# A change to a kernel

A Trainium2 kernel in raw Bass. Each change is traced through the code before it is run; then its result is given, and at the end why.

## The inputs

From the reference program:

~~~python
kernel_name = 'mk_gnn_preln_d2_gnn_r8_d529f2'
~~~

The reference program's inputs, by name, type and shape:

~~~text
x: float32 [6250, 512]
src: int32 [100000]
dst: int32 [100000]
L0_gnn_W: float32 [8, 512, 64]
L0_gnn_att_w: float32 [8, 128]
L1_gnn_norm1_g: float32 [512]
L1_gnn_norm1_b: float32 [512]
L1_gnn_norm2_g: float32 [512]
L1_gnn_norm2_b: float32 [512]
L1_gnn_W_conv: float32 [512, 512]
L1_gnn_b_conv: float32 [512]
L1_gnn_Wq: float32 [512, 512]
L1_gnn_Wk: float32 [512, 512]
L1_gnn_Wv: float32 [512, 512]
L1_gnn_Wo: float32 [512, 512]
L1_gnn_proj: float32 [256, 64]
~~~

## The kernel

This version passes the check below. Parts that the changes do not touch are left out, as marked.

~~~python
from contextlib import ExitStack
import concourse.bass as bass
from concourse import mybir
P = 128
F32 = mybir.dt.float32
BF16 = mybir.dt.bfloat16
I32 = mybir.dt.int32
I16 = mybir.dt.int16
ALU = mybir.AluOpType
ACT = mybir.ActivationFunctionType
AX_X = mybir.AxisListType.X
N = 6250
E = 100000
D = 512
KD = D // P
H, O = 8, 64
TILES = (N + P - 1) // P
LAST = N - (TILES - 1) * P
HO = O + 1
ACC_W = H * HO
# ... lines 21 to 25 left out
COLS = 1024
# ... lines 27 to 38 left out
PAD_SPAN = COLS // 4
assert N <= PAD_MINOR and 2 * (P - 1) + PAD_SPAN <= min(N, 1 << 10) and PAD_COLS <= PAD_SPAN
AD_W = 14 * D
assert EDGE_ROWS * EDGE_COLS == E and 2 * PAD_COLS >= LOT - 1 and 2 * TILES <= P and P * COLS == 1 << ALL_BITS
SB = COLS // P
LOTS = SB // 2
# ... lines 45 to 48 left out
CH = 2 * SB
# ... lines 50 to 55 left out
M = 256
# ... lines 57 to 61 left out
        self.sem, self.names, self.n = sem, list(names), 0
        self.at = {name: i + 1 for i, name in enumerate(self.names)}
        assert len(self.at) == len(self.names)
    def done(self, instruction, name):
        assert self.names[self.n] == name, (self.names[self.n], name)
        self.n += 1
        instruction.then_inc(self.sem, 1)
    def wait(self, engine, name):
        engine.wait_ge(self.sem, self.at[name])
def build(nc, x, src, dst, W0, att_w, norm1_g, norm1_b, norm2_g, norm2_b, W_conv, b_conv, Wq, Wk, Wv, Wo, proj, out):
    with ExitStack() as ctx:
# ... lines 73 to 76 left out
        def sem(name):
            return ctx.enter_context(nc.semaphore(name))
        v, s, g, pet = nc.vector, nc.scalar, nc.gpsimd, nc.tensor
# ... lines 80 to 83 left out
        x1_table = nc.dram_tensor("x1_table", (TILES * P, D), F32).ap()
        h1_table = nc.dram_tensor("h1_table", (TILES * P, D), F32).ap()
        acc = sb("acc", [P, TILES, ACC_W], F32)
        big = sb("big", [P, BIG_W], F32)
        minorA = sb("minorA", [P, SB, P], I16)
        minorB = sb("minorB", [P, SB, P], I16)
        nodeB = sb("nodeB", [P, SB, P], BF16)
        tables = sb("tables", [P, 2, LOTS, P], I32)
        tileA = tables[0:1, 0, :, :].rearrange("p a r -> p (a r)").rearrange("p (r a) -> p r a", a=LOTS)
        onehot = sb("onehot", [P, 2, SB, P], F32)
        onehotT0 = sb("onehotT0", [P, COLS], BF16)
# ... lines 95 to 98 left out
        def load_tiles(engine, table, row, first=0):
# ... lines 100 to 108 left out
        pad_keys = sb("pad_keys", [P, PAD_SPAN], I32)
        ones = sb("ones", [P, H], F32)
# ... lines 111 to 122 left out
        stat = sb("stat", [P, 4, TILES], F32)
# ... lines 124 to 130 left out
        small = sb("small", [P, 96], F32)
# ... lines 132 to 134 left out
        rows2_flat = part_of(SB * D, SB // 2 * D)
        ad_flat = part_of(SB * D + SB // 2 * D, AD_W)
        keys_flat = part_of(SB * D + SB // 2 * D + AD_W, 2 * COLS)
        wk_flat = part_of(SB * D + SB // 2 * D + AD_W + 2 * COLS, 2 * COLS)
        rows = rows_flat.rearrange("p (a b) -> p a b", b=D)
# ... lines 140 to 174 left out
        psA = pb("psA", [P, COLS], F32)
        psB = pb("psB", [P, COLS], F32)
        psCD = pb("psCD", [P, 3 * 512], F32)
        psC, psD = psCD[:, 0:COLS], psCD[:, COLS:3 * 512]
# ... lines 179 to 210 left out
        for flat, at in spaces.values():
# ... lines 212 to 218 left out
        dve_link = sem("dve_link")
# ... lines 220 to 244 left out
        hold = sem("hold")
        look_ready = sem("look_ready")
        done = sem("done")
        DENSE_PAIRS = TILES // 2
        CROSSINGS = 2 * (ALL_BITS - ROW_BITS)
        class Sort:
            def __init__(self, name, bufs, ps, copied, own_stages):
                self.bufs, self.ps, self.copied = bufs, ps, copied
                self.step, self.turned = sem("sort_step" + name), sem("turned" + name)
# ... lines 254 to 309 left out
        head_cols = acc_flat.rearrange("p (t h w) -> p t h w", t=TILES, w=HO)
# ... lines 311 to 324 left out
        x_in = [sem(f"x_in{q}") for q in range(4)]
        x_last = sem("x_last")
        zeroed = sem("zeroed")
        normed = sem("normed")
        moments = sem("moments")
        x1_ready = sem("x1_ready")
        x1_stored = sem("x1_stored")
        var1_ready = sem("var1_ready")
        rstd1_ready = sem("rstd1_ready")
        h1_ready = sem("h1_ready")
        h1_stored = [sem(f"h1_stored{q}") for q in range(4)]
        den_ready = sem("den_ready")
# ... lines 337 to 353 stand in the diff
        mean1, var1, dif1 = (keyX[:, 512 + 64 * n:512 + 64 * n + TILES] for n in range(3))
        def load_nodes(sp, r, q):
            sp.dma_start(nodes_all[:, q, :], slot_nodes[r, :].broadcast_to([P, COLS])).then_inc(row_loaded[q], 16)
        def load_masks(sp, b):
            sp.dma_start(breaks[:, b.k, 0:P], mask_table[bass.ds(b(P, 0), P), :]).then_inc(masks_in[b.k], 16)
            sp.dma_start(chunk_marks[0:H, b.k, :, :], chunk_table[:, bass.ds(b(CH, 0), CH)].unsqueeze(0)
                         .broadcast_to([H, 2, CH])).then_inc(masks_in[b.k], 16)
        def layer0_sync(sp):
            sp.wait_ge(slots_stored, 16 * (1 + H + 2))
            sp.wait_ge(look_ready, 1)
            for q in range(2):
                load_nodes(sp, slice(q, q + 1), q)
            for n in range(2):
                load_masks(sp, batch(n))
            def next_nodes(b, q):
                sp.wait_ge(onehotT_ready, b(2, q + 1))
                load_nodes(sp, bass.ds(b(2, q + 2), 1), q)
# ... lines 371 to 377 left out
            with sp.Fori(0, BATCHES // 2 - 1) as i:
# ... lines 379 to 386 left out
                sp.wait_ge(masks_in[k], 32 * ((BATCHES + 1 - k) // 2))
            sp.wait_ge(lot_added, ADD_CREDIT + ROWS * LOTS)
            for q in range(4):
# ... lines 390 to 414 stand in the diff
                for q in range(2):
                    pool.wait_ge(idx2, b(2, q + 1))
                    if under_sort and q == 1:
                        pool.wait_ge(sortB_done, 1)
                    for a in range(LOTS):
                        pool.wait_ge(lot_ps, b(LB, q * LOTS + a + 1))
                        pool.sem_inc(hold, 1)
                        for u in (2 * a, 2 * a + 1):
                            g.indirect_dma_start(ring[:, b.k, q * SB + u, :], None, feat_table,
                                                 bass.IndirectOffsetOnAxis(ap=idx[:, 2 * b.k + q, u:u + 1], axis=0)).then_inc(rows_arrived[b.k], 16)
# ... lines 425 to 427 left out
            with pool.Fori(1, BATCHES // 2) as i:
# ... lines 429 to 432 left out
            def scale_sums(t):
                row = head_cols[:, bass.ds(t, 1), :, 0:O].rearrange("p a h o -> p (a h) o")
                g.tensor_tensor(row, row, maxd[:, bass.ds(t, 1), :].rearrange("p a h -> p (a h)").unsqueeze(2)
                                .broadcast_to([P, H, O]), ALU.mult).then_inc(x_scaled, 1)
# ... lines 437 to 439 left out
        def layer0_scalar(act, link, links):
            def put_indices(minor_t, r, q, signal):
                s.copy(idx[:, q, :], minor_t[:, :, bass.ds(r, 1)].rearrange("p b a -> p (b a)")).then_inc(signal, 1)
# ... lines 443 to 447 left out
            def keep_onehot(b, q):
                act.wait_ge(turned_ps, b(2, q + 1))
                s.copy(onehot[:, q, :, :].rearrange("p b n -> p (b n)"), onehot_ps).then_inc(onehot_ready, 1)
# ... lines 451 to 465 left out
            def feed(b, this=None):
# ... lines 467 to 470 left out
                act.sem_inc(hold, 1)
                wait_count(act, weights_turned, b(1, 0))
                s.copy(dst_logit.rearrange("p (c h) -> p c h", h=H), ring[:, b.k, :, ACC_W:ROW_W]).then_inc(dst_kept, 1)
                act.wait_ge(logit_done, b(1, 1))
                s.copy(logit, logit_ps).then_inc(logit_kept, 1)
                keep_onehot(b, 0)
                for q in range(2):
                    put_indices(minorA, b(2, 4 + q), 2 * b.k + q, idx2)
# ... lines 479 to 487 left out
            for r in range(4):
                put_indices(minorA, r, r, idx2)
            keep_parts(batch(0))
            feed(batch(0))
            with act.Fori(0, BATCHES // 2) as i:
                for c in range(2):
# ... lines 494 to 547 stand in the diff
                dve.wait_ge(row_loaded[q], b(16, 16))
                wait_count(dve, turned_ps, b(2, q - 1))
                v.tensor_scalar(onehotT[q], nodes_all[:, q, :], iota_col[:, 0:1], None,
# ... lines 551 to 567 left out
            def carry_runs(b):
                continues, passes = chunk_marks[0:H, b.k, 0, :], chunk_marks[0:H, b.k, 1, :]
                now, last = running[0:H, b.k, :], running[0:H, 1 - b.k, CH:CH + 1]
                v.tensor_copy(now[:, 0:1], last).then_inc(carry_step, 1)
# ... lines 572 to 583 left out
            def find_tops(b):
# ... lines 585 to 596 left out
                v.tensor_tensor(drop[0:H, :], carry[0:H, 0:1], top[0:H, 0:1], ALU.subtract).then_inc(top_step, 1)
                after(6)
                v.tensor_tensor(top, logit, top, ALU.subtract).then_inc(top_step, 1)
            def make_factors(b):
                dve.wait_ge(factor_done, b(1, 1))
                v.scalar_tensor_tensor(factors[0:H, :], ident[0:H, 0:H], factor[0:H, 0:1], ident[0:H, 0:H],
                                       ALU.mult, ALU.subtract).then_inc(factors_ready, 1)
            def rescale(b, tile):
                dve.wait_ge(lot_added, b(LB, ADD_CREDIT))
                row = head_cols[:, bass.ds(tile, 1), :, :].rearrange("p a h w -> p (a h) w")
# ... lines 607 to 654 left out
            dve.sem_inc(lot_added, ADD_CREDIT)
# ... lines 656 to 659 left out
            with dve.Fori(0, BATCHES // 2) as i:
                for c in range(2):
                    pass_batch(Batch(i, c), Batch(i, c + 1))
            pass_batch(batch(BATCHES - 1), None)
            dve.wait_ge(lot_added, ADD_CREDIT + ROWS * LOTS)
# ... lines 665 to 739 stand in the diff
                pe.wait_ge(onehotT_ready, b(2, q + 1))
                if q == 0:
                    wait_count(pe, parts_kept, b(1, 0))
                    wait_count(pe, logit_kept, b(1, 0))
                for u in range(SB):
                    ins = pet.matmul(look_ps_of[:, q, u, :, :].rearrange("p n h -> p (n h)"),
                                     onehotT[q][:, u * P:(u + 1) * P],
                                     look[:, bass.ds(tiles[u // 2], 1), :, :].rearrange("p a n h -> p (a n h)"),
# ... lines 748 to 820 left out
            with pe.Fori(0, BATCHES // 2) as i:
# ... lines 822 to 827 left out
        Wc_s = blocks(ad_flat[:, 0:KD * D])
        Wq_s = blocks(ad_flat[:, 4 * D:8 * D])
        Wk_s = blocks(ad_flat[:, 8 * D:12 * D])
# ... lines 831 to 837 stand in the diff
        def scratch(width):
            at[0] += width
            assert at[0] <= TILES * ACC_W
            return acc_flat[:, at[0] - width:at[0]]
        attnT = scratch(KD * MAXN).rearrange("p (k n) -> p k n", k=KD)
        hT = rows2_flat[:, 2 * D:2 * D + KD * MAXN].rearrange("p (k n) -> p k n", k=KD)
        qT = nodes_all[:, :, :].rearrange("p q c -> p (q c)").bitcast(F32).rearrange("p (j n) -> p j n", j=KD)
# ... lines 845 to 847 left out
        uk = scratch(H * NT * M).rearrange("p (h t m) -> p h t m", h=H, t=NT)
# ... lines 849 to 873 left out
        SPE = Steps(sem("att_pe"), ["hT", "projT", "qT", "kT", "v0", "v1", "diag"] + [f"uk{h}" for h in hs] +
                    ["kmT", "kmB", "uq0", "uq1", "kv0"] +
                    [n for h in hs for n in [f"qfT{h}"] + ([f"uq{h + 2}"] if h < H - 2 else []) +
                     ([f"kv{h + 1}"] if h < H - 1 else []) + [f"at{h}"]] + ["aT", "wo", "last"])
        SACT = Steps(sem("att_act"), ["hT", "projT", "qT", "kT", "sq"] + [f"uk{h}" for h in hs] + [f"ek{h}" for h in hs] +
                     ["eq0", "eq1"] + [n for h in hs for n in [f"qfT{h}"] + ([f"eq{h + 2}"] if h < H - 2 else [])] +
                     ["aT", "wo"])
        SDVE = Steps(sem("att_dve"), ["ones", "v0", "v1", "diag", "sel", "ones_mat"] + [f"mk{h}" for h in range(4)] +
                     ["sums"] + [f"mk{h}" for h in range(4, H)] +
# ... lines 883 to 886 left out
                      [f"zd{h}", f"zr{h}", f"at{h}"]] + ["hat0", "hat1"])
        colsum = stat[:, 1, 0:8]
        vecs = alphas[:, :, :].rearrange("p t c -> p (t c)")
# ... lines 890 to 896 stand in the diff
        SHIFT_ROW = 9
        bn1_shift = sem("bn1_shift")
        bn1_ps = sem("bn1_ps")
        acc_cleared = sem("acc_cleared")
        rows_l1 = row_bufs((rows_flat, 4), (ad_flat[:, 6 * D:], 4), (rows2_flat, 2), (wk_flat, 2))
# ... lines 902 to 915 left out
        def lot1_sums(r, b):
            return (psA[:, 0:D], psA[:, D:2 * D], psB[:, 0:D], psB[:, D:2 * D], psD, psE[:, :])[(r.c * SB + b) % SUMS1]
# ... lines 918 to 975 left out
        x1_in = [sem(f"x1_in{n}") for n in range(AHEAD - 8)] + row_loaded + masks_in + x_in
# ... lines 977 to 982 left out
        scale_ps2, shift_ps2 = psB[:, 0:D], psB[:, D:2 * D]
        scale2, shift2, mean2, var2, sd2, g2c, b2c = (vecs[:, 28 + KD * n:28 + KD * (n + 1)] for n in range(7))
        spread2 = [ad_flat[:, (6 + n) * D:(7 + n) * D] for n in range(2)]
# ... lines 986 to 991 left out
        def wait_h1_stored(engine):
            for q in range(4):
                engine.wait_ge(h1_stored[q], 16 * (QUADS + (q == 0)))
        def load_attention(sp):
            for w, place in ((Wq, Wq_s), (Wk, Wk_s), (Wv, Wv_s)):
                sp.dma_start(place, w_by_block(w)).then_inc(Wqkv_loaded, 16)
            for u in range(2):
                sp.dma_start(proj_s[:, :, u, :], proj.rearrange("(t p) d -> p t d", p=P)).then_inc(proj_loaded, 16)
# ... lines 1000 to 1009 stand in the diff
            SPE.wait(sp, "wo")
            for vector, place in ((norm2_g, g2c), (norm2_b, b2c)):
                sp.dma_start(place, vector.rearrange("(k p) -> p k", p=P), allow_slow_non_contiguous=True).then_inc(g2_loaded, 16)
            sp.wait_ge(lot1_added, ADD1_CREDIT + ROWS1 * SB)
            for q in range(2):
                sp.dma_start(h_in[:, q, :], h1_table[q * P:(q + 1) * P, :]).then_inc(hc_in[q], 16)
            def load_x1(t):
                sp.dma_start(x1_places[t % AHEAD], x1_table[t * P:(t + 1) * P, :]).then_inc(x1_in[t % AHEAD], 16)
            for t in range(AHEAD):
                load_x1(t)
            with sp.Fori(0, DENSE_PAIRS - 1) as i:
                for q in range(2):
                    sp.wait_ge(y_ready, i * 2 + (q + 1))
                    sp.dma_start(h_in[:, q, :], h1_table[bass.ds(i * (2 * P) + (2 + q) * P, P), :]).then_inc(hc_in[q], 16)
            sp.wait_ge(y_ready, TILES - 2)
            sp.dma_start(h_in[:, 0, :], h1_table[(TILES - 1) * P:TILES * P, :]).then_inc(hc_in[0], 16)
# ... lines 1026 to 1034 left out
            for q in range(4):
                sp.wait_ge(out_stored[q], 16 * (QUADS + (q == 0)))
        def layer1_gpsimd(pool):
            pool.wait_ge(h1_ready, SCRATCH // ACC_W)
            pool.wait_ge(hA_ready, NT)
# ... lines 1040 to 1052 stand in the diff
                    for b in range(4 * hf, 4 * hf + 4):
                        g.indirect_dma_start(rows_l1[LOTS * r.place + b // 2][:, b % 2 * D:(b % 2 + 1) * D], None, h1_table,
                                             bass.IndirectOffsetOnAxis(ap=idx[:, r.place, b:b + 1], axis=0)).then_inc(h_arrived[r.place][hf], 16)
            for c in range(CYCLE):
                gather_row(Row(None, c))
            with pool.Fori(1, ROWS1 // CYCLE) as i:
# ... lines 1059 to 1066 left out
            def add_y(t, q, n=P):
                y = acc[0:n, bass.ds(t, 1), 0:D].rearrange("p a d -> p (a d)")
                g.tensor_tensor(ysum[0:n, :], ysum[0:n, :], y, ALU.add).then_inc(y_summed, 1)
                g.tensor_tensor(ysum2[0:n, :], ysum2[0:n, :], ysq[0:n, q, :], ALU.add).then_inc(y_summed, 1)
            with pool.Fori(0, DENSE_PAIRS) as i:
                for q in range(2):
                    pool.wait_ge(y_kept, i * 2 + (q + 1))
                    pool.sem_inc(hold, 1)
                    add_y(i * 2 + q, q)
                    pool.wait_ge(y_summed, i * 4 + (2 * q + 2))
                    pool.sem_inc(hold, 1)
# ... lines 1078 to 1086 left out
        def layer1_scalar(act, link, links, put_indices):
# ... lines 1088 to 1090 left out
            act.wait_ge(x1_stored, 16 * TILES)
            for h in hs:
                if h == 5:
                    act.wait_ge(bn1_step, 4)
                    s.activation(sd_c, var_c, ACT.Sqrt, bias=small[:, 0:1]).then_inc(bn1_sd, 1)
                SPE.wait(act, f"uk{h}")
                done(s.copy(uk[:, h, :, :].rearrange("p t m -> p (t m)"), (psA, psB)[h // 2 % 2][:, h % 2 * 512:h % 2 * 512 + 512]), f"uk{h}")
            SDVE.wait(act, "bk")
            SACT.wait(act, f"uk{H - 1}")
# ... lines 1100 to 1103 left out
            def exp_q(h):
                SDVE.wait(act, f"bq{h}")
                if h >= 2:
                    SPE.wait(act, f"qfT{h - 2}")
# ... lines 1108 to 1113 left out
            for h in hs:
                SPE.wait(act, f"qfT{h}")
                if h >= 2:
                    SPE.wait(act, f"at{h - 2}")
# ... lines 1118 to 1120 left out
            SPE.wait(act, "aT")
            done(s.copy(attnT.rearrange("p k n -> p (k n)"), psA[:, :]), "aT")
            SPE.wait(act, "wo")
            done(s.copy(hattn.rearrange("p t d -> p (t d)"), psB[:, :]), "wo")
            def next_indices(r):
                for u in range(2):
                    act.wait_ge(h_arrived[r.place][u], r.turn(64, 64))
                act.sem_inc(hold, 1)
                put_indices(minorB, r(1, RING1), r.place, idx3)
                act.wait_ge(counted1, r(1, 1))
                s.copy(counts[:, bass.ds(r(SB, 0), SB)], counts_ps).then_inc(counts_kept, 1)
            act.sem_inc(counts_kept, 1)
            each_row(act, 0, next_indices)
            act.wait_ge(deg_step, DEG_AT["countsT_ps"])
            s.copy(countsT[:, 0:(BLOCKS1 - 1) * P], countsT_ps[:, 0:(BLOCKS1 - 1) * P]).then_inc(deg_step, 1)
# ... lines 1136 to 1138 left out
            def turn_out(t, q, first=False):
# ... lines 1140 to 1142 left out
                s.copy(aggT[:, q, :], psC[:, q * 512:(q + 1) * 512]).then_inc(aggT_ready, 1)
            def keep_y(t, q, first=False):
                act.wait_ge(y_ready, t + 1)
                act.sem_inc(hold, 1)
                if not first:
                    act.wait_ge(y_summed, t * 2 - 2)
                s.activation(ysq[:, q, :], acc[:, bass.ds(t, 1), 0:D].rearrange("p a d -> p (a d)"),
                             ACT.Square).then_inc(y_kept, 1)
# ... lines 1151 to 1161 left out
            s.activation(sd2, var2, ACT.Sqrt, bias=small[:, 0:1]).then_inc(bn2_sd, 1)
        def layer1_vector(dve, link, links):
            done = SDVE.done
            dve.wait_ge(x1_stored, 16 * TILES)
            done(v.memset(values, 1.0), "ones")
            SDVE.wait(dve, "ones")
            for t, ps in enumerate((psD, psE)):
                SPE.wait(dve, f"v{t}")
                done(v.tensor_copy(values[:, t, :, 0:DH], ps[:, :].rearrange("p (h d) -> p h d", h=H)), f"v{t}")
            SPE.wait(dve, "diag")
# ... lines 1172 to 1176 left out
            def max_k(h):
                SACT.wait(dve, f"uk{h}")
                done(v.tensor_reduce(mxk[:, h:h + 1], uk[:, h, :, :].rearrange("p t m -> p (t m)"), AX_X, ALU.max), f"mk{h}")
            k = [0]
            def step(ins, wait=True):
# ... lines 1182 to 1187 left out
            dve.wait_ge(colsum_ps, 1)
            done(v.tensor_copy(colsum, psC[:, 0:8]), "sums")
            dve.wait_ge(vec_loaded, 32)
            SDVE.wait(dve, "sums")
# ... lines 1192 to 1201 left out
            v.tensor_copy(shift_wide, shift_c.unsqueeze(2).broadcast_to([P, KD, P])).then_inc(bn1_shift, 1)
            for h in range(5, H):
                max_k(h)
            SPE.wait(dve, "kmT")
# ... lines 1206 to 1208 left out
            SPE.wait(dve, "kmB")
# ... lines 1210 to 1212 left out
            def max_q(h):
                SPE.wait(dve, f"uq{h}")
# ... lines 1215 to 1219 left out
            def shift_k(h):
                SACT.wait(dve, f"ek{h}")
                done(v.tensor_scalar(uk[:, h, :, :], uk[:, h, :, :], M ** -0.5, KEPS, ALU.mult, ALU.add), f"kf{h}")
            def keep_kv(h):
                SPE.wait(dve, f"kv{h}")
                if h >= 2:
                    SPE.wait(dve, f"at{h - 2}")
# ... lines 1227 to 1232 left out
            def shift_q(h):
                SACT.wait(dve, f"eq{h}")
# ... lines 1235 to 1239 left out
            for h in hs:
# ... lines 1241 to 1247 left out
                SPE.wait(dve, f"at{h}")
# ... lines 1249 to 1257 left out
            dve.sem_inc(lot1_added, ADD1_CREDIT - 1)
# ... lines 1259 to 1266 left out
            SPE.wait(dve, "aT")
# ... lines 1268 to 1274 left out
            SPE.wait(dve, "wo")
            step(v.memset(acc_flat[:, SCRATCH:SCRATCH + KD * MAXN], 0.0))
            SPE.wait(dve, "last")
            step(v.memset(acc_flat[:, SELECT_AT:], 0.0))
            SACT.wait(dve, "wo")
# ... lines 1280 to 1282 left out
            dve.sem_inc(lot1_added, 1)
# ... lines 1284 to 1301 left out
            def average(t, q, first=False):
                if not first:
                    dve.wait_ge(aggT_ps, t - 1)
                v.tensor_scalar(aggn[:, q, :], acc[:, bass.ds(t, 1), 0:D].rearrange("p a d -> p (a d)"),
                                rdeg[:, bass.ds(t, 1)], None, ALU.mult).then_inc(aggn_ready, 1)
# ... lines 1307 to 1320 left out
            for t in range(NT):
                average(t + 2, t)
                link(make_y(t, t, 16, True))
                v.tensor_tensor(acc[:, t, 0:D], acc[:, t, 0:D], hattn[:, t, :], ALU.add).then_inc(y_ready, 1)
# ... lines 1325 to 1353 left out
            step2(v.tensor_tensor(shift2, b2c, shift2, ALU.subtract))
            on_diagonals(shift2, 1)
            dve.wait_ge(spread2_ps, 2)
            def finish(t, q, first=False):
                if not first:
                    dve.wait_ge(out_ready, t - 3)
                v.tensor_tensor(tbuf[:, q, :], acc[:, bass.ds(t, 1), 0:D].rearrange("p a d -> p (a d)"), scale_ps2,
# ... lines 1361 to 1365 left out
            with dve.Fori(1, QUADS) as i:
                for q in range(4):
                    finish(i * 4 + q, q)
            finish(TILES - 1, 0)
# ... lines 1370 to 1375 stand in the diff
                    ins = pet.transpose(psC[:, k * MAXN + t * P:k * MAXN + (t + 1) * P], hA[:, t, k * P:(k + 1) * P], ident)
            done(ins, "hT")
            pe.wait_ge(proj_loaded, 32)
# ... lines 1379 to 1384 stand in the diff
                if name == "kT":
                    SACT.wait(pe, "qT")
                for j in range(KD):
# ... lines 1388 to 1399 stand in the diff
                    for t in range(NT):
                        c = 512 + n * 16 + 4 * j + t
                        at = j * MAXN + t * P
# ... lines 1403 to 1409 stand in the diff
                j, o = h // 2, DH * (h % 2)
                for t in range(NT):
                    ins = pet.matmul(half_bank(h)[:, t * M:(t + 1) * M], tT[o:o + DH, j, t * P:(t + 1) * P],
                                     projT[o:o + DH, :], start=True, stop=True)
                done(ins, f"{name}{h}")
# ... lines 1415 to 1423 stand in the diff
            pe.wait_ge(bn1_shift, 1)
            pe.wait_ge(Wc_loaded, 16)
            SDVE.wait(pe, "v1")
            for k in range(KD):
                ins = pet.matmul(psE[:, :], shift_wide[:, k, :], Wc_s[:, k, :], start=(k == 0), stop=(k == KD - 1))
            ins.then_inc(bn1_ps, 1)
            SDVE.wait(pe, f"mk{H - 1}")
            done(pet.transpose(psC[0:H, 0:P], mxk, ident), "kmT")
            SDVE.wait(pe, "kmd")
            done(pet.matmul(psC[:, 512:512 + H], ones_mat[0:H, :], kmd[0:H, :], start=True, stop=True), "kmB")
            SACT.wait(pe, f"uk{H - 1}")
# ... lines 1435 to 1443 left out
            features(qT, 0, "uq")
            features(qT, 1, "uq")
            sum_kv(0)
            for h in hs:
                SDVE.wait(pe, f"qf{h}")
                if h >= 2:
                    SACT.wait(pe, f"qfT{h - 2}")
# ... lines 1451 to 1457 left out
                if h < H - 2:
                    if h + 2 >= 4:
                        SACT.wait(pe, f"eq{h - 2}")
# ... lines 1461 to 1463 left out
                SACT.wait(pe, f"qfT{h}")
# ... lines 1465 to 1476 left out
            SACT.wait(pe, f"eq{H - 1}")
# ... lines 1478 to 1481 left out
            SACT.wait(pe, "aT")
# ... lines 1483 to 1492 left out
            SACT.wait(pe, "wo")
# ... lines 1494 to 1549 left out
            for n, row in enumerate((scale_ps2, shift_ps2)):
                pe.wait_ge(diag2_ready, (n + 1) * KD)
                pet.matmul(row, ones_mat, spread2[n], start=True, stop=True).then_inc(spread2_ps, 1)
        N_CONST = 11
        @block.sync
        def _(sp):
# ... lines 1556 to 1568 left out
            sp.dma_start(acc[0:LAST, TILES - 1, 0:D], x[(TILES - 1) * P:N, :]).then_inc(x_loaded[2], 16)
            with sp.Fori(0, DENSE_PAIRS) as i:
                for q in range(2):
                    sp.wait_ge(feat_ready, i * 2 + (q + 1))
                    sp.dma_start(feat_table[bass.ds(i * (2 * P) + q * P, P), :], fbuf[:, q, :]).then_inc(feat_stored[q], 16)
# ... lines 1574 to 1610 left out
        def _(act):
            links = [0]
            def link(ins):
                links[0] += 1
                ins.then_inc(act_link, 1)
                act.wait_ge(act_link, links[0])
            act.wait_ge(consts, N_CONST)
            def statistics(function, column):
                for t in range(TILES):
                    if t in (0, 12, 24):
                        act.wait_ge(x_loaded[t // 12], 48 if t == 24 else 16)
                    if t >= 2:
                        act.wait_ge(act_link, links[0] - 1)
                    s.activation(junk[:, t % 2, :], acc[:, t, 0:D], function,
                                 accum_out=stat[:, column, t:t + 1]).then_inc(act_link, 1)
                    links[0] += 1
                act.wait_ge(act_link, links[0])
            statistics(ACT.Identity, 0)
            link(s.mul(stat[:, 1, :], stat[:, 0, :], -1.0 / D))
            for t in range(TILES):
                if t >= 2:
                    act.wait_ge(act_link, links[0] - 1)
                s.activation(junk[:, t % 2, :], acc[:, t, 0:D], ACT.Square, bias=stat[:, 1, t:t + 1],
                             accum_out=stat[:, 2, t:t + 1]).then_inc(act_link, 1)
                links[0] += 1
            act.wait_ge(act_link, links[0])
            s.activation(stat[:, 3, :], stat[:, 2, :], ACT.Sqrt, scale=1.0 / D, bias=small[:, 0:1]).then_inc(var_ready, 1)
            act.wait_ge(rstd_ready, 1)
            def make_h(t, q):
                s.activation(hbuf[:, q, :], acc[:, bass.ds(t, 1), 0:D].rearrange("p a d -> p (a d)"), ACT.Relu,
                             scale=stat[:, 3, bass.ds(t, 1)], bias=stat[:, 1, bass.ds(t, 1)]).then_inc(h_ready, 1)
            def copy_hT(t, q, first=False):
# ... lines 1643 to 1645 left out
                s.copy(hTbuf[:, q, :], psC[:, 0:D]).then_inc(hT_ready, 1)
# ... lines 1647 to 1662 left out
            def flip(srt, n):
                step, at = srt.plan[n]
                act.wait_ge(srt.step, step - 1)
                s.activation(srt.bufs[:, at, :], srt.bufs[:, at ^ 1, :], ACT.Identity,
                             scale=signs[:, n // 2 + 1:n // 2 + 2]).then_inc(srt.step, 1)
# ... lines 1668 to 1694 left out
        def _(dve):
            links = [0]
            def link(ins):
                links[0] += 1
                ins.then_inc(dve_link, 1)
                dve.wait_ge(dve_link, links[0])
# ... lines 1701 to 1808 left out
            def sort_both(first, last, begin=0, end=ROW_BITS):
                for m in range(first, last + 1):
                    for j in list(range(m - 1, -1, -1))[begin:end]:
                        dve.wait_ge(sortA.step, sortA.steps)
                        source, target = (both_keys[:, :, at * COLS:(at + 1) * COLS].rearrange(
# ... lines 1814 to 1937 left out
        def _(pe):
            pe.wait_ge(consts, N_CONST)
            def cross(srt, n):
                step, at = srt.plan[n]
# ... lines 1942 to 2031 left out
~~~

## The check

Each version is built for the chip and then run in the instruction-level simulator with its race detector on. The run must end, and the outputs must be finite and agree with the reference within bounds. A version can fail by a data race, a semaphore race, a deadlock, NaN or inf, wrong values, a read of memory that it has not written, or a refusal by the build. The simulator fills memory that was never written with NaN and refuses most reads of bytes that still belong to an earlier tile.

## Change 1, to the kernel above

~~~diff
--- before.py
+++ after.py
@@ -337,17 +337,27 @@
         x_scaled = sem("x_scaled")
         hA_ready = sem("hA_ready")
         squared = sem("squared")
-        sums_cleared = sem("sums_cleared")
+        sums_step = sem("sums_step")
         h_summed = sem("h_summed")
         sq_summed = sem("sq_summed")
         colsum_ps = sem("colsum_ps")
         xin = rows[:, 0:4, :]
-        xlast = rows[:, 4, :]
+        xlast = ad_flat[:, 12 * D:13 * D]
         hout = ad_flat[:, 0:4 * D].rearrange("p (q d) -> p q d", q=4)
         hsq = rows[:, 4:8, :]
-        hsum, hsqsum = rows[:, 0, :], rows[:, 1, :]
-        hsum_ps, hsqsum_ps = psA[:, 0:D], psB[:, 0:D]
+        odd_squares = onehotT0[:, :].bitcast(F32)
+        hsum_row = minorA[0:1, :, :].rearrange("p b r -> p (b r)").bitcast(F32)
+        hsqsum_row = tables[0:1, 0, :, :].rearrange("p a r -> p (a r)").bitcast(F32)
+        odd_squares_ps, hsum_ps, hsqsum_ps = psB[:, 0:D], psA[0:1, D:2 * D], psB[0:1, D:2 * D]
         sums_out = sem("sums_out")
+        squares_crossed = sem("squares_crossed")
+        GROUPS = [(0, 8), (8, 16), (16, 24), (24, 32), (32, 40), (40, 45), (45, TILES)]
+        STORE_LAG = 5
+        def group_of(t):
+            return next(n for n, (first, end) in enumerate(GROUPS) if first <= t < end)
+        def h1_store_slot(t):
+            first, end = GROUPS[group_of(t)]
+            return min(TILES - 1, end + STORE_LAG + (t - first) // 2)
         QUADS = TILES // 4
         assert TILES == 4 * QUADS + 1
         bnst = keyX[:, 0:6 * TILES].rearrange("p (t c) -> p t c", c=6)
@@ -390,25 +400,18 @@
                 sp.dma_start(xin[:, q, :], x[q * P:(q + 1) * P, :]).then_inc(x_in[q], 16)
             sp.wait_ge(zeroed, 1)
             sp.dma_start(xlast[0:LAST, :], x[(TILES - 1) * P:N, :]).then_inc(x_last, 16)
-            def store_x1(i, q):
-                sp.wait_ge(x1_ready, i * 4 + (q + 1))
-                sp.dma_start(x1_table[bass.ds(i * (4 * P) + q * P, P), :],
-                             acc[:, bass.ds(i * 4 + q, 1), 0:D].rearrange("p a d -> p (a d)")).then_inc(x1_stored, 16)
-            with sp.Fori(0, QUADS - 1) as i:
-                for q in range(4):
-                    store_x1(i, q)
-                    sp.dma_start(xin[:, q, :], x[bass.ds(i * (4 * P) + (4 + q) * P, P), :]).then_inc(x_in[q], 16)
-            for q in range(4):
-                store_x1(QUADS - 1, q)
-            sp.wait_ge(x1_ready, TILES)
-            sp.dma_start(x1_table[(TILES - 1) * P:TILES * P, :], acc[:, TILES - 1, 0:D]).then_inc(x1_stored, 16)
+            def store_h1(t):
+                sp.wait_ge(h1_ready, t + 1)
+                sp.dma_start(h1_table[t * P:(t + 1) * P, :], hout[:, t % 4, :]).then_inc(h1_stored[t % 4], 16)
             load_attention(sp)
-            with sp.Fori(0, QUADS) as i:
-                for q in range(4):
-                    sp.wait_ge(h1_ready, i * 4 + (q + 1))
-                    sp.dma_start(h1_table[bass.ds(i * (4 * P) + q * P, P), :], hout[:, q, :]).then_inc(h1_stored[q], 16)
-            sp.wait_ge(h1_ready, TILES)
-            sp.dma_start(h1_table[(TILES - 1) * P:TILES * P, :], hout[:, 0, :]).then_inc(h1_stored[0], 16)
+            for t in range(TILES):
+                sp.wait_ge(x1_ready, t + 1)
+                sp.dma_start(x1_table[t * P:(t + 1) * P, :], acc[:, t, 0:D]).then_inc(x1_stored, 16)
+                if t + 4 < TILES - 1:
+                    sp.dma_start(xin[:, t % 4, :], x[(t + 4) * P:(t + 5) * P, :]).then_inc(x_in[t % 4], 16)
+                for u in range(TILES):
+                    if h1_store_slot(u) == t:
+                        store_h1(u)
             layer1_sync(sp)
         def layer0_gpsimd(pool):
             def gather_batch(b, under_sort=False):
@@ -494,54 +497,47 @@
                     feed(Batch(i, c + 1), Batch(i, c))
             for a in range(OWN, LB):
                 weigh_late(batch(BATCHES - 1), a)
-            act.wait_ge(moments, 1)
-            s.activation(stat[:, 2, :], var1, ACT.Sqrt, bias=small[:, 0:1]).then_inc(var1_ready, 1)
-            act.wait_ge(rstd1_ready, 1)
             def make_h1(target, t):
-                return s.activation(target, acc[:, bass.ds(t, 1), 0:D].rearrange("p a d -> p (a d)"), ACT.Relu,
-                                    scale=stat[:, 3, bass.ds(t, 1)], bias=stat[:, 1, bass.ds(t, 1)])
-            def square_h1(q):
-                s.activation(hsq[:, q, :], hout[:, q, :], ACT.Square).then_inc(squared, 1)
-            for q in range(4):
-                make_h1(hout[:, q, :], q).then_inc(h1_ready, 1)
-                act.wait_ge(h1_ready, q + 1)
-                square_h1(q)
+                return s.activation(target, acc[:, t, 0:D], ACT.Relu, scale=stat[:, 3, t:t + 1], bias=stat[:, 1, t:t + 1])
+            def make_group(n):
+                first, end = GROUPS[n]
+                act.wait_ge(moments, n + 1)
+                s.activation(stat[:, 2, first:end], var1[:, first:end], ACT.Sqrt, bias=small[:, 0:1]).then_inc(var1_ready, 1)
+                act.wait_ge(rstd1_ready, n + 1)
+                for t in range(first, end):
+                    q = t % 4
+                    if t >= 4:
+                        act.wait_ge(h_summed, t - 3)
+                        act.wait_ge(h1_stored[q], 16 * (t // 4))
+                    make_h1(hout[:, q, :], t).then_inc(h1_ready, 1)
+                    act.wait_ge(h1_ready, t + 1)
+                    if t >= 4 and t % 2 == 0:
+                        act.wait_ge(squares_crossed, t // 2 - 1)
+                    if t >= 4 and t % 2 == 1:
+                        act.wait_ge(sq_summed, t // 2 - 1)
+                    s.activation(hsq[:, q, :], hout[:, q, :], ACT.Square).then_inc(squared, 1)
+            done = SACT.done
+            make_group(0)
             for n in range(NT):
                 make_h1(hA[:, n, :], n).then_inc(hA_ready, 1)
-            def make_quads(first, last):
-                with act.Fori(first, last) as i:
-                    for q in range(4):
-                        act.wait_ge(h_summed, i * 4 + (q - 3))
-                        act.wait_ge(h1_stored[q], i * 16)
-                        act.sem_inc(hold, 1)
-                        make_h1(hout[:, q, :], i * 4 + q).then_inc(h1_ready, 1)
-                        act.wait_ge(h1_ready, i * 4 + (q + 1))
-                        act.wait_ge(sq_summed, i * 4 + (q - 3))
-                        act.sem_inc(hold, 1)
-                        square_h1(q)
-            done = SACT.done
-            make_quads(1, 3)
+            make_group(1)
             SPE.wait(act, "hT")
             done(s.copy(hT.rearrange("p k n -> p (k n)"), psC[:, :]), "hT")
             SPE.wait(act, "projT")
             done(s.copy(projT, psE[:, 0:M]), "projT")
-            make_quads(3, 6)
+            make_group(2)
             SPE.wait(act, "qT")
             done(s.mul(qT.rearrange("p k n -> p (k n)"), psC[:, :], SCALE), "qT")
-            make_quads(6, 9)
+            make_group(3)
             SPE.wait(act, "kT")
             done(s.mul(kT.rearrange("p k n -> p (k n)"), psC[:, :], SCALE), "kT")
             SACT.wait(act, "kT")
             s.activation(q_squares, qT.rearrange("p j n -> p (j n)"), ACT.Square)
             done(s.activation(k_squares, kT.rearrange("p j n -> p (j n)"), ACT.Square), "sq")
-            make_quads(9, QUADS)
-            act.wait_ge(h_summed, TILES - 4)
-            act.wait_ge(h1_stored[0], 16 * QUADS)
-            act.sem_inc(hold, 1)
-            make_h1(hout[:, 0, :], TILES - 1).then_inc(h1_ready, 1)
-            act.wait_ge(h1_ready, TILES)
-            act.wait_ge(sq_summed, TILES - 4)
-            square_h1(0)
+            for n in range(4, len(GROUPS)):
+                make_group(n)
+            act.wait_ge(h_summed, TILES)
+            s.copy(hsum_row, hsum_ps).then_inc(sums_out, 1)
             layer1_scalar(act, link, links, put_indices)
         def layer0_vector(dve, link, links):
             def make_onehotT(b, q):
@@ -665,75 +661,65 @@
             v.memset(xlast, 0.0).then_inc(zeroed, 1)
             link(v.tensor_scalar(maxd[:, :, :], head_cols[:, :, :, O], 1e-30, None, ALU.max))
             v.reciprocal(maxd[:, :, :], maxd[:, :, :]).then_inc(den_ready, 1)
+            v.memset(odd_squares_ps, 0.0).then_inc(sums_step, 1)
+            dve.wait_ge(sums_step, 1)
             def make_x1(t, xt):
-                row = acc[:, bass.ds(t, 1), 0:D].rearrange("p a (h o) -> p (a h) o", h=H)
-                sums = head_cols[:, bass.ds(t, 1), :, 0:O].rearrange("p a h o -> p (a h) o")
+                row = acc[:, t, 0:D].rearrange("p (h o) -> p h o", h=H)
                 dve.wait_ge(x_scaled, t + 1)
-                v.scalar_tensor_tensor(row, sums, 0.0, xt.rearrange("p (h o) -> p h o", h=H), ALU.max,
+                v.scalar_tensor_tensor(row, head_cols[:, t, :, 0:O], 0.0, xt.rearrange("p (h o) -> p h o", h=H), ALU.max,
                                        ALU.add).then_inc(x1_ready, 1)
             def row_moments(t):
                 dve.wait_ge(x1_ready, t + 1)
-                dve.sem_inc(hold, 1)
-                v.bn_stats(bnst[:, bass.ds(t, 1), :].rearrange("p a c -> p (a c)"),
-                           acc[:, bass.ds(t, 1), 0:D].rearrange("p a d -> p (a d)")).then_inc(normed, 1)
-            for q in range(4):
-                dve.wait_ge(x_in[q], 16)
-                make_x1(q, xin[:, q, :])
-                if q > 0:
-                    row_moments(q - 1)
-            with dve.Fori(1, QUADS) as i:
-                for q in range(4):
-                    dve.wait_ge(x_in[q], i * 16 + 16)
-                    make_x1(i * 4 + q, xin[:, q, :])
-                    row_moments(i * 4 + (q - 1))
-            dve.wait_ge(x_last, 16)
-            make_x1(TILES - 1, xlast)
-            row_moments(TILES - 2)
-            row_moments(TILES - 1)
-            dve.wait_ge(normed, TILES)
-            link(v.tensor_tensor(mean1, bnst[:, :, 1], bnst[:, :, 4], ALU.add))
-            link(v.tensor_tensor(dif1, bnst[:, :, 1], bnst[:, :, 4], ALU.subtract))
-            link(v.tensor_tensor(dif1, dif1, dif1, ALU.mult))
-            link(v.tensor_tensor(var1, bnst[:, :, 2], bnst[:, :, 5], ALU.add))
-            link(v.tensor_scalar(var1, var1, 1.0 / D, None, ALU.mult))
-            v.scalar_tensor_tensor(var1, dif1, 0.25, var1, ALU.mult, ALU.add).then_inc(moments, 1)
-            dve.wait_ge(var1_ready, 1)
-            link(v.reciprocal(stat[:, 3, :], stat[:, 2, :]))
-            v.scalar_tensor_tensor(stat[:, 1, :], mean1, -0.5, stat[:, 3, :], ALU.mult, ALU.mult).then_inc(rstd1_ready, 1)
-            for total in (hsum_ps, hsqsum_ps):
-                v.memset(total, 0.0).then_inc(sums_cleared, 1)
-            def sum_h1(q):
-                v.tensor_tensor(hsum_ps, hsum_ps, hout[:, q, :], ALU.add).then_inc(h_summed, 1)
-            def sum_square(q):
-                v.tensor_tensor(hsqsum_ps, hsqsum_ps, hsq[:, q, :], ALU.add).then_inc(sq_summed, 1)
-            dve.wait_ge(sums_cleared, 2)
-            for q in range(4):
-                dve.wait_ge(h1_ready, q + 1)
-                if q > 0:
-                    dve.wait_ge(h_summed, q)
-                sum_h1(q)
-                dve.wait_ge(squared, q + 1)
-                if q > 0:
-                    dve.wait_ge(sq_summed, q)
-                sum_square(q)
-            with dve.Fori(1, QUADS) as i:
-                for q in range(4):
-                    dve.wait_ge(h1_ready, i * 4 + (q + 1))
-                    dve.wait_ge(h_summed, i * 4 + q)
-                    sum_h1(q)
-                    dve.wait_ge(squared, i * 4 + (q + 1))
-                    dve.wait_ge(sq_summed, i * 4 + q)
-                    sum_square(q)
-            dve.wait_ge(h1_ready, TILES)
-            dve.wait_ge(h_summed, TILES - 1)
-            sum_h1(0)
-            dve.wait_ge(squared, TILES)
-            dve.wait_ge(sq_summed, TILES - 1)
-            sum_square(0)
-            dve.wait_ge(h_summed, TILES)
-            v.tensor_copy(hsum, hsum_ps).then_inc(sums_out, 1)
-            dve.wait_ge(sq_summed, TILES)
-            v.tensor_copy(hsqsum, hsqsum_ps).then_inc(sums_out, 1)
+                v.bn_stats(bnst[:, t, :], acc[:, t, 0:D]).then_inc(normed, 1)
+            def group_moments(n, step):
+                first, end = GROUPS[n]
+                of = slice(first, end)
+                if step > 0:
+                    dve.wait_ge(dve_link, links[0])
+                if step == 0:
+                    dve.wait_ge(normed, end)
+                    v.tensor_tensor(dif1[:, of], bnst[:, of, 1], bnst[:, of, 4], ALU.subtract).then_inc(dve_link, 1)
+                    v.tensor_tensor(mean1[:, of], bnst[:, of, 1], bnst[:, of, 4], ALU.add).then_inc(dve_link, 1)
+                    v.tensor_tensor(var1[:, of], bnst[:, of, 2], bnst[:, of, 5], ALU.add).then_inc(dve_link, 1)
+                    links[0] += 3
+                if step == 1:
+                    v.scalar_tensor_tensor(dif1[:, of], dif1[:, of], 0.25, dif1[:, of], ALU.mult, ALU.mult).then_inc(dve_link, 1)
+                    links[0] += 1
+                if step == 2:
+                    v.scalar_tensor_tensor(var1[:, of], var1[:, of], 1.0 / D, dif1[:, of], ALU.mult, ALU.add).then_inc(moments, 1)
+                if step == 3:
+                    dve.wait_ge(var1_ready, n + 1)
+                    v.reciprocal(stat[:, 3, of], stat[:, 2, of]).then_inc(dve_link, 1)
+                    links[0] += 1
+                if step == 4:
+                    v.scalar_tensor_tensor(stat[:, 1, of], mean1[:, of], -0.5, stat[:, 3, of], ALU.mult, ALU.mult).then_inc(rstd1_ready, 1)
+            def sum_square(t):
+                dve.wait_ge(squared, t + 1)
+                if t > 1:
+                    dve.wait_ge(sq_summed, t // 2)
+                v.tensor_tensor(odd_squares_ps, odd_squares_ps, hsq[:, t % 4, :], ALU.add).then_inc(sq_summed, 1)
+            SQUARE_LAG = 13
+            for t in range(TILES + 5):
+                if t < TILES - 1:
+                    dve.wait_ge(x_in[t % 4], 16 * (t // 4 + 1))
+                    make_x1(t, xin[:, t % 4, :])
+                if t == TILES - 1:
+                    dve.wait_ge(x_last, 16)
+                    make_x1(t, xlast)
+                if 0 < t <= TILES:
+                    row_moments(t - 1)
+                if t >= SQUARE_LAG and (t - SQUARE_LAG) % 2 == 1:
+                    sum_square(t - SQUARE_LAG)
+                for n, (first, end) in enumerate(GROUPS):
+                    if 0 <= t - end < 5:
+                        group_moments(n, t - end)
+            for t in range(TILES + 5 - SQUARE_LAG, TILES):
+                if t % 2 == 1:
+                    sum_square(t)
+            dve.wait_ge(sq_summed, TILES // 2)
+            v.tensor_copy(odd_squares, odd_squares_ps).then_inc(sums_step, 1)
+            dve.wait_ge(squares_crossed, TILES // 2 + 2)
+            v.tensor_copy(hsqsum_row, hsqsum_ps).then_inc(sums_step, 1)
             layer1_vector(dve, link, links)
         def layer0_tensor(pe, turn_fields):
             def look_up(b, q, tiles):
@@ -831,7 +817,7 @@
         Wv_s = blocks(wk[:, :, :].rearrange("p a c -> p (a c)"))
         Wo_s = blocks(keys[:, :, :].rearrange("p a c -> p (a c)"))
         proj_s = rows2_flat[:, 0:2 * MT * DH].rearrange("p (t u d) -> p t u d", t=MT, u=2)
-        projT = rows2_flat[:, 256:256 + M]
+        projT = pad_keys[:, :].bitcast(F32)
         ones_mat = onehotT0[:, :].bitcast(F32)[:, 0:P]
         SCRATCH = 28 * ACC_W
         at = [SCRATCH]
@@ -890,7 +876,7 @@
         g1c, b1c = vecs[:, 0:KD], vecs[:, 4:4 + KD]
         mean_c, var_c, scale_c, shift_c, sd_c = (vecs[:, 8 + 4 * n:12 + 4 * n] for n in range(5))
         shift_rows, bias_rows = (ad_flat[:, (4 + n) * D:(5 + n) * D] for n in range(2))
-        shift_wide = rows2_flat[:, D:D + KD * P].rearrange("p (k m) -> p k m", k=KD)
+        shift_wide = minorA[:, :, :].rearrange("p b r -> p (b r)").bitcast(F32).rearrange("p (k m) -> p k m", k=KD)
         y_ps = psB[:, :].rearrange("p (q d) -> p q d", q=2)
         bn1_sd = sem("bn1_sd")
         bn1_step = sem("bn1_step")
@@ -1000,10 +986,11 @@
             for vector, place in ((norm1_g, g1c), (norm1_b, b1c)):
                 sp.dma_start(place, vector.rearrange("(k p) -> p k", p=P), allow_slow_non_contiguous=True).then_inc(vec_loaded, 16)
         def layer1_sync(sp):
-            sp.wait_ge(rstd1_ready, 1)
+            sp.wait_ge(rstd1_ready, len(GROUPS))
             sp.dma_start(Wo_s, w_by_block(Wo)).then_inc(Wo_loaded, 16)
             wait_h1_stored(sp)
-            sp.wait_ge(sums_out, 2)
+            sp.wait_ge(h_summed, TILES)
+            sp.wait_ge(squared, TILES)
             sp.dma_start(Wc_s, w_by_block(W_conv)).then_inc(Wc_loaded, 16)
             SPE.wait(sp, "kT")
             sp.dma_start(bias_rows, row_of(b_conv).broadcast_to([P, D])).then_inc(bc_loaded, 16)
@@ -1040,13 +1027,14 @@
             pool.wait_ge(x1_stored, 16 * TILES)
             g.memset(acc_flat[:, 0:SCRATCH], 0.0).then_inc(acc_cleared, 1)
             wait_h1_stored(pool)
-            pool.wait_ge(colsum_ps, 1)
+            pool.wait_ge(squares_crossed, TILES // 2 + 1)
+            pool.wait_ge(sq_summed, TILES // 2)
             SPE.wait(pool, "kT")
             pool.sem_inc(hold, 1)
             def gather_row(r):
                 pool.wait_ge(idx3, r(1, 1))
                 if r.i is None and r.c == RING1 - 1:
-                    SPE.wait(pool, "aT")
+                    SPE.wait(pool, "v1")
                 for hf in range(2):
                     pool.wait_ge(lot1_ps, r(SB, 4 * hf + 4))
                     pool.sem_inc(hold, 1)
@@ -1370,6 +1358,14 @@
         def layer1_tensor(pe):
             done = SPE.done
             pe.sem_inc(lot1_ps, LOT1_CREDIT)
+            def sum_tiles(first, end):
+                for t in range(first, end):
+                    pe.wait_ge(h1_ready, t + 1)
+                    pet.matmul(hsum_ps, ones[:, 0:1], hout[:, t % 4, :], start=(t == 0), stop=(t == TILES - 1)).then_inc(h_summed, 1)
+                    if t % 2 == 0:
+                        pe.wait_ge(squared, t + 1)
+                        pet.matmul(hsqsum_ps, ones[:, 0:1], hsq[:, t % 4, :], start=(t == 0), stop=False).then_inc(squares_crossed, 1)
+            sum_tiles(0, 8)
             pe.wait_ge(hA_ready, NT)
             for k in range(KD):
                 for t in range(NT):
@@ -1379,6 +1375,7 @@
             for t in range(MT):
                 ins = pet.transpose(psE[:, t * P:(t + 1) * P], proj_s[:, t, :, :].rearrange("p u d -> p (u d)"), ident)
             done(ins, "projT")
+            sum_tiles(8, 16)
             SACT.wait(pe, "hT")
             pe.wait_ge(Wqkv_loaded, 48)
             for w, name in ((Wq_s, "qT"), (Wk_s, "kT")):
@@ -1388,12 +1385,17 @@
                     for k in range(KD):
                         ins = pet.matmul(psC[:, j * MAXN:(j + 1) * MAXN], w[:, k, j * P:(j + 1) * P], hT[:, k, :],
                                          start=(k == 0), stop=(k == KD - 1))
-                done(ins, name)
+                    if j == KD - 1:
+                        done(ins, name)
+                    at = GROUPS[2 if name == "qT" else 3][0] + 2 * j
+                    sum_tiles(at, at + 2)
             SACT.wait(pe, "projT")
             for t, ps in enumerate((psD, psE)):
                 for k in range(KD):
                     ins = pet.matmul(ps[:, :], hT[:, k, t * P:(t + 1) * P], Wv_s[:, k, :], start=(k == 0), stop=(k == KD - 1))
                 done(ins, f"v{t}")
+                sum_tiles(32 + 2 * t, 34 + 2 * t)
+            sum_tiles(36, 40)
             SACT.wait(pe, "sq")
             for n in range(2):
                 for j in range(KD):
@@ -1403,7 +1405,7 @@
                         ins = pet.matmul(psC[:, c:c + 3:2], (q_squares, k_squares)[n][:, at:at + P], half[:, :],
                                          start=True, stop=True)
             done(ins, "diag")
-            pe.wait_ge(sums_out, 2)
+            sum_tiles(40, TILES)
             def half_bank(h):
                 return (psA, psB)[h // 2 % 2][:, h % 2 * 512:h % 2 * 512 + 512]
             def features(tT, h, name):
@@ -1415,9 +1417,15 @@
             for h in hs:
                 if h == 4:
                     for k in range(2 * KD):
-                        ins = pet.matmul(psC[:, k:k + 1], (hsum, hsqsum)[k // KD][:, (k % KD) * P:(k % KD + 1) * P],
-                                         ones[:, 0:1], start=True, stop=True)
+                        ins = pet.matmul(psC[:, k:k + 1], (hsum_row, hsqsum_row)[k // KD][:, (k % KD) * P:(k % KD + 1) * P],
+                                         ones[0:1, 0:1], start=True, stop=True)
                     ins.then_inc(colsum_ps, 1)
+                if h == 1:
+                    pe.wait_ge(sums_step, 2)
+                    pet.matmul(hsqsum_ps, ones[:, 0:1], odd_squares, start=False, stop=True).then_inc(squares_crossed, 1)
+                    pe.wait_ge(sums_out, 1)
+                if h == 3:
+                    pe.wait_ge(sums_step, 3)
                 if h >= 4:
                     SACT.wait(pe, f"uk{h - 4}")
                 features(kT, h, "uk")
~~~

### Trace

1. The diff, in order.
   - Names: `sums_cleared` becomes `sums_step`; `xlast` moves to `ad_flat[:, 12*D:13*D]`. `odd_squares` is placed in `onehotT0`, `hsum_row` in `minorA`, `hsqsum_row` in `tables`. PSUM: `odd_squares_ps` is psB bank 0, `hsum_ps` psA bank 1, `hsqsum_ps` psB bank 1. New: `squares_crossed`, `GROUPS`, `h1_store_slot`.
   - Sync: one unrolled loop of x1 stores, x loads and h1 stores, with `load_attention` ahead of it.
   - Scalar: `make_group`. Vector: grouped moments and odd squares only.
   - `projT` moves to `pad_keys`, `shift_wide` to `minorA`. `layer1_sync` and `layer1_gpsimd` waits change.
   - Tensor: `sum_tiles` is interleaved, then a final crossing at h == 1.

2. Shapes. TILES = 49, SB = 8, LOTS = 4. `minorA` holds 8*128 I16 = 512 F32 per partition, which is D and also KD*P. `tables[0:1, 0]` holds 4*128 = 512. `onehotT0` holds 1024 BF16 = 512 F32. `pad_keys` has PAD_SPAN = 256 = M. `ad_flat` is 14*D wide; Wq and Wk fill 4D..12D and `hout` 0..4D, so `xlast` at 12D is disjoint. All fit.

3. PSUM legality. Each new matmul writes [1, 512] fp32, one bank. `sum_square` has one PSUM input and one SBUF input, which the Trainium skill's PSUM page allows for VectorE. TensorE writes psB bank 1 while VectorE updates psB bank 0; these are different banks, so no collision. The accumulations stay open in psA bank 1 and psB bank 1 while other `start=True` matmuls go to psC, psD, psE and psA bank 0; none clears their bits.

4. Counts. Even tiles 0..48 give 25 increments of `squares_crossed`, and the odd crossing makes 26 = TILES//2 + 2. Odd tiles give 24 of `sq_summed` = TILES//2. In `make_group`, t = 4 waits `squares_crossed` >= 1 (tile 0), t = 5 waits `sq_summed` >= 1 (tile 1), t = 47 waits 22 (tile 43), t = 48 waits 23 (tile 44). `h_summed` >= t-3 covers tile t-4. `h1_stored[q]` >= 16*(t//4) covers the same tile. Exact throughout.

5. Does Vector hang on Scalar at step 3? Group 0: moments at slot 10, rstd at 12. Group 1 step 3 at slot 19 needs tile 7 squared; that needs `sum_square(3)`, at slot 16. Group 3 at slot 35 needs tile 23, hence `sum_square(19)` at slot 32. Group 5 at slot 48 needs tile 39, hence `sum_square(35)`, at slot 48 but before `group_moments`. Group 6 at slot 52 needs tile 43, hence `sum_square(39)`, also earlier in slot 52. The tail loop runs 41, 43, 45, 47. No cycle.

6. Does Sync starve Vector? The x tile for Vector slot s is issued in Sync slot s-4. Group 0 stores sit at slots 13..16; tile 0 needs rstd from Vector slot 12, fed by Sync slot 8. For a group of eight, the last tile is stored at end+8 and needs `sum_square(end-5)` or earlier, at Vector slot end+8 at most; that slot's x was issued at Sync end+4, before this group's stores begin. For the late groups all stores clip to slot 48, after the last x load at slot 43. Within slot 48 the order is 38..48, matching production. Closed.

7. Scalar against Tensor. Group 1 needs `h_summed` up to 12, and `sum_tiles(8, 16)` waits for nothing later than hA, proj and tile readiness. Group 2's tile 23 needs 20, met after j = 1 of qT. Group 3's tile 31 needs 28, met after j = 1 of kT. `done(ins, "kT")` comes before `sum_tiles(30, 32)`. Apart from the `sum_tiles` calls ahead of them in the queue, v0, v1 and diag need only hT, weights, projT and sq. No cycle.

8. Tensor at h == 1 waits `sums_step` 2, which Vector reaches after `sq_summed` 24. Scalar's `sums_out` needs `h_summed` 49 from `sum_tiles(40, TILES)`, already issued. Vector then waits `squares_crossed` 26 before entering `layer1_vector`; the printed lines before h == 1 have no SDVE wait. No hang.

9. Bank reuse by `features`: h = 1 overwrites psA bank 1 after `sums_out` 1; h = 2 overwrites psB bank 0 after `sums_step` 2; h = 3 overwrites psB bank 1 after `sums_step` 3. Each reader has finished.

10. Could `ones_mat`, in `onehotT0`, overwrite `odd_squares` under its matmul? Its write is in `layer1_vector`, behind `dve.wait_ge(squares_crossed, TILES // 2 + 2)`. Closed. `shift_wide` overwrites `hsum_row` only after `dve.wait_ge(colsum_ps, 1)`.

11. Ring of layer 1. Place 0 (rows) covers `hsq`: the Pool queue waits `squares_crossed` 25 and `sq_summed` 24, both sides' readers. Place 1 (ad from 6D) covers Wq and Wk, behind `kT`, and `xlast`, read before `x1_stored` completes. Place 2 covers proj, hT and Wv; all are read by "v1". `projT` and `shift_wide` have moved away. Wc over `hout` waits on stores, `h_summed` 49 and `squared` 49.

12. Does dropping the wait on 36 finished tiles before `q_squares` matter, since group 3 ends at tile 31? The places of `kT` and `q_squares` are in lines left out. The old code wrote them with no `x1_stored` wait, so a location outside `acc` is likely.

13. `dve_link`: steps 1 to 4 wait on `links[0]`, three increments at step 0 and one at steps 1 and 3. At slot 49 group 5's step 4 runs before group 6's step 0, and waits for the reciprocal. `rstd1_ready` covers both stat columns. The variance formula is unchanged: 0.25*dif² + sum/D.

14. Values: even squares through `ones`, odd squares summed per partition and crossed once; [1, 128] rows against `ones[0:1, 0:1]` give the column sums. The old order kept totals per partition; the sum is the same apart from rounding. `x_in` still totals 12 increments per slot, so reuse in layer 1 keeps its counts. Wo waits `rstd1_ready` 7, after all reads of `keyX`.

15. Forecast: every traced dependency closes. The riskiest new access is the read of `odd_squares` in `onehotT0` beside the later `ones_mat` write, closed by the wait on `squares_crossed` 26. The residual risk lies in unseen placements, with `load_attention` and hA now earlier. The version should pass.

Verdict before the run: it passes the check (chance of passing: 77 in 100).

### Result

The version passed the check. It also gave the right result on a Trainium2 chip.

## Why change 1 passed

A near version deadlocked:

~~~text
DeadlockException: Deadlock detected!
simulate(): machine quiescent with 42 timeline(s) still parked — deadlock:
  core 0 I-1104: parked on SemWait { wait: SyncWait { sync_type: semaphore, id: 186, ant_name: Some("h1_stored0"), wait_mode: sem_ge_imm, wait_value: Some(208), wait_reg: None }, receive_overhead_ns: 8 }
  core 0 I-3094: parked on SemWait { wait: SyncWait { sync_type: semaphore, id: 196, ant_name: Some("sq_summed"), wait_mode: sem_ge_imm, wait_value: Some(17), wait_reg: None }, receive_overhead_ns: 8 }
[cut]
~~~

From that version to this one:

~~~diff
--- before.py
+++ after.py
@@ -699,5 +699,5 @@
                     dve.wait_ge(sq_summed, t // 2)
                 v.tensor_tensor(odd_squares_ps, odd_squares_ps, hsq[:, t % 4, :], ALU.add).then_inc(sq_summed, 1)
-            SQUARE_LAG = 15
+            SQUARE_LAG = 13
             for t in range(TILES + 5):
                 if t < TILES - 1:
@@ -709,9 +709,9 @@
                 if 0 < t <= TILES:
                     row_moments(t - 1)
+                if t >= SQUARE_LAG and (t - SQUARE_LAG) % 2 == 1:
+                    sum_square(t - SQUARE_LAG)
                 for n, (first, end) in enumerate(GROUPS):
                     if 0 <= t - end < 5:
                         group_moments(n, t - end)
-                if t >= SQUARE_LAG and (t - SQUARE_LAG) % 2 == 1:
-                    sum_square(t - SQUARE_LAG)
             for t in range(TILES + 5 - SQUARE_LAG, TILES):
                 if t % 2 == 1:
~~~

The tightest places in the Vector queue are slot 48 and, with the same margin, slot 52 (group 6, tile 43, `sum_square(39)`). At slot 48, the first of them, `group_moments(5, 3)` runs `dve.wait_ge(var1_ready, n + 1)`, for 6. Scalar gives the sixth increment only after `make_group(4)`, tiles 32 to 39. Tile 39 runs `act.wait_ge(sq_summed, t // 2 - 1)`, for 18, so tile 35 must be summed. With `SQUARE_LAG = 13`, `sum_square(35)` is issued in slot 48, above the `group_moments` loop, so Vector does not wait behind its own later work.

In the near version the lag was 15 and the sum stood below that loop. `sum_square(33)`, the 17th, then fell in slot 48 behind the wait for `var1_ready` 6, while tile 37 needed `sq_summed` 17. That matches the parked `wait_value: Some(17)`; its owner is likely Scalar, as the message names no engine. The parked `h1_stored0` wait for 208 = 16 * 13 is `wait_h1_stored`, a follower, likely on Pool.

By count both edits are needed: lag 15 with the new order puts `sum_square(35)` in slot 50, and lag 13 with the old order puts it behind the wait (neither run). The rule comes from the code: an in-order queue must issue an increment before its own wait that depends on it.

The trace in hindsight. The forecast was right. Step 5 decided it: "Group 5 at slot 48 needs tile 39, hence `sum_square(35)`, at slot 48 but before `group_moments`" is exactly the margin that the near version lacked. Step 12 rests on left-out lines for the places of `kT` and `q_squares`, and infers them from the old waits. Step 8 rests on printed lines only. Step 15 names the `odd_squares` read as the riskiest access, although step 5 held the tighter place. The pass settles in the simulator the doubt over the unseen places and the earlier `hA`; the chip's right result is a separate observation.

To carry over. When a reduction is issued a fixed lag behind a software-pipelined loop, compute for every group, short ones included, the slot of the sum that its blocking wait needs, and check the order of the two inside that slot.
